# A change to a kernel

A Trainium2 kernel in raw Bass. Each change is traced through the code before it is run; then its result is given, and at the end why.

## The inputs

From the reference program:

~~~python
kernel_name = 'mk_sandwich_d2_jaxref_r8_7b5e5b'
~~~

The reference program's inputs, by name, type and shape:

~~~text
L0_attn_x: float32 [8, 256, 128]
L0_attn_w_qkv: float32 [384, 128]
L0_attn_w_out: float32 [128, 128]
L0_attn_b_out: float32 [128]
L0_attn_norm_g: float32 [1, 16, 1, 1]
L0_attn_norm_b: float32 [1, 16, 1, 1]
L0_ffn_Wqkv: float32 [6, 128, 3072]
L0_ffn_q_scale: float32 [6, 64]
L0_ffn_k_scale: float32 [6, 64]
L0_ffn_Wo: float32 [6, 1024, 128]
L0_ffn_ln_g: float32 [6, 128]
L0_ffn_ln_b: float32 [6, 128]
L0_ffn_W1: float32 [6, 128, 682]
L0_ffn_b1: float32 [6, 682]
L0_ffn_W2: float32 [6, 341, 128]
L0_ffn_b2: float32 [6, 128]
L1_attn_Wq: float32 [128, 128]
L1_attn_Wk: float32 [128, 128]
L1_attn_Wv: float32 [128, 128]
L1_attn_Wo: float32 [128, 128]
L1_attn_rel_emb: float32 [32, 16]
L1_ffn_gate_w: float32 [128, 8]
L1_ffn_gate_b: float32 [8]
L1_ffn_w1: float32 [8, 128, 512]
L1_ffn_b1: float32 [8, 512]
L1_ffn_w2: float32 [8, 512, 128]
L1_ffn_b2: float32 [8, 128]
~~~

## The kernel

This version passes the check below. Parts that the changes do not touch are left out, as marked.

~~~python
from contextlib import ExitStack
import concourse.bass as bass
from concourse import mybir
from concourse.alu_op_type import AluOpType as ALU
ACT = mybir.ActivationFunctionType
F32 = mybir.dt.float32
BF16 = mybir.dt.bfloat16
AX = mybir.AxisListType.X
P = 128
B, S, DIM, H = 8, 256, 128, 16
TOK = B * S
DEPTH = 6
ITEMS = DEPTH * B
DH = 64
PAIRS = H // 2
WIN = 32
NW = S // WIN
FF = int(DIM * 4 * 2 / 3)
# ... lines 19 to 34 left out
LN_S4 = LN_S3 + 3 * B
# ... lines 36 to 42 left out
JOBS = [job for y in range(4)
        for job in ((0, range(y, H, 4)), (1, range(y, H // 2, 4)), (1, range(H // 2 + y, H, 4)))]
NJ = len(JOBS)
LAG = 4
GATE_OPS, TAIL_OPS = 13, 6
def wait(eng, s, value):
    if not isinstance(value, int) or value > 0:
        eng.wait_ge(s, value)
def build(nc, a, out):
    ctx = ExitStack()
    with ctx:
        def sb(name, shape, dt=F32):
            return ctx.enter_context(nc.sbuf_tensor(name, shape, dt))
        def sem(name):
            return ctx.enter_context(nc.semaphore(name))
        bank = [ctx.enter_context(nc.psum_tensor(f"bank{i}", [P, 512], F32)) for i in range(3)]
        quad = ctx.enter_context(nc.psum_tensor("quad", [P, 4, 512], F32))
        sbank, obank = quad[:, 0:2, :], quad[:, 2:4, :]
        bank += [sbank[:, 0, :], sbank[:, 1, :]]
        lnbank = ctx.enter_context(nc.psum_tensor("lnbank", [P, 512], F32))
# ... lines 63 to 67 left out
        ident, onesm, blk = const("ident"), const("onesm"), const("blk")
        ident_bf = cbf[:, 0:P]
        maskv = cbf[:, P:].rearrange("p (r n) -> p r n", r=2)
        X = sb("X", [P, B, S])
        Z = sb("Z", [P, B, S])
        qk = sb("qk", [P, 16, 512])
# ... lines 74 to 97 left out
        qn = work[:, 1]
        t1 = work[:, 2]
        t2 = work[:, 3]
        rot = qk[:, 0:8, :]
# ... lines 102 to 108 stand in the diff
        hT = sb("hT", [P, 3, S])
        vflat = vp[:, :, :, :].rearrange("p w q n -> p (w q n)")
        qTf = qT[:, :, :].rearrange("p a t -> p (a t)")
        aoTf = aoT[:, :, :].rearrange("p a t -> p (a t)")
        kTf = kT[:, :, :].rearrange("p a t -> p (a t)")
# ... lines 114 to 120 left out
        bias = sb("bias", [P, H, S])
        sh = sb("sh", [P, 2, 512])
        px = sb("px", [P, 2, 512])
        pT = sb("pT", [P, 2, 512])
        ao = sb("ao", [P, 2, 512])
# ... lines 126 to 140 left out
        mw2 = [f[:, 0:NE * EF // 2].rearrange("p (e c n) -> p e c n", e=NE // 2, c=4) for f in (kTf, tabf)]
        relv = sb("relv", [WIN, H])
        uh = sb("uh", [H, 384])
        relu_dram = nc.dram_tensor("rel_by_distance", [H, 384], F32)
        s3w = wqk[:, 0:5 * P]
# ... lines 146 to 157 stand in the diff
        mb1 = sb("mb1", [P, NE, 4])
        mb2 = sb("mb2", [P, NE, DIM])
        s4xn = (t1[:, 0, :], lnt[:, :])
        s4x = ao[:, 0, :]
        s4xt = (t1[:, 1, :], aoTf[:, 0:512])
# ... lines 163 to 166 left out
        cmp1, cmp2, cmp3 = (ge[:, i, :].rearrange("p (i n) -> p i n", i=4) for i in range(3))
# ... lines 168 to 179 left out
        ld_tables = sem("ld_tables")
        ld_const, ld_x, ld_s1, ld_vec = sem("ld_const"), sem("ld_x"), sem("ld_s1"), sem("ld_vec")
        ld_qk = [[sem(f"ld_{n}{half}") for half in range(2)] for n in "qk"]
        ld_v = sem("ld_v")
        ld_o, ld_w1, ld_w2 = sem("ld_o"), sem("ld_w1"), sem("ld_w2")
        ld_s3, ld_s4, ld_gate = sem("ld_s3"), sem("ld_s4"), sem("ld_gate")
        rel_in = sem("rel_in")
        stored = sem("stored")
        vp_cleared = sem("vp_cleared")
        cleared, tab_done, masks_cast = sem("cleared"), sem("tab_done"), sem("masks_cast")
        ln_mean, ln_d, ln_sq, ln_var, ln_eps, ln_rstd, ln_wide, ln_done = (
            sem("ln_" + n) for n in ("mean", "d", "sq", "var", "eps", "rstd", "wide", "done"))
        s1 = {n: sem("s1_" + n) for n in ("wt", "wts", "xt", "x", "qkv", "sb", "kv", "sb2", "g", "bd", "u", "pr", "n2",
                                          "n2m", "nr", "rn", "qg", "o", "os", "y", "ys", "x1")}
        z_ready = sem("z_ready")
        xs_ready = sem("xs_ready")
        p_full, v_full, t_full = sem("p_full"), sem("v_full"), sem("t_full")
        v_even = [sem("v_even0"), sem("v_even1")]
        v_done, t_done = sem("v_done"), sem("t_done")
        sq_done, n2_raw, n2_done, rn_done = sem("sq_done"), sem("n2_raw"), sem("n2_done"), sem("rn_done")
        parts_done, sum_done, rot_done = sem("parts_done"), sem("sum_done"), sem("rot_done")
        sc_full, po_full, hd_full, ct_full = sem("sc_full"), sem("po_full"), sem("hd_full"), sem("ct_full")
        mx_done, sh_done, px_done = sem("mx_done"), sem("sh_done"), sem("px_done")
        seeded = sem("seeded")
        pt_full, pt_done = sem("pt_full"), sem("pt_done")
        ot_full, ot_done = sem("ot_full"), sem("ot_done")
# ... lines 206 to 213 stand in the diff
        s1bank = bank + [obank[:, 0, :], obank[:, 1, :], lnbank]
        def group(stream, j):
            return stream[:, 2 * j:2 * j + 2, :].rearrange("p b t -> p (b t)")
        block = ctx.enter_context(nc.Block())
        @block.sync
        def _(sp):
# ... lines 220 to 233 left out
            def load_qk(l, kind, half):
                lo = kind * H * DH + half * 512
                sp.dma_start(wqk[:, lo:lo + 512], a["L0_ffn_Wqkv"][l, :, lo:lo + 512]).then_inc(ld_qk[kind][half], 16)
# ... lines 237 to 255 left out
            for half, t in ((0, b1a), (1, b1g)):
                for c in range(3):
                    n = P if c < 2 else FFR
                    lo = half * FF + c * P
                    sp.dma_start(t[0:n, c, :], a["L0_ffn_b1"][:, lo:lo + n].rearrange("l p -> p l"), allow_slow_non_contiguous=True).then_inc(ld_vec, 16)
            sp.wait_ge(s3["ub"], 1)
# ... lines 262 to 268 left out
            def load_xs(t, b, odd):
                if t < B:
                    sp.wait_ge(ln_done, unit1(b // 2, 2) + 1)
                else:
                    wait(sp, z_ready, t + 1)
# ... lines 274 to 276 left out
            def spread_values(t, j, slot):
                w = 2 * j + 2 * slot
                for o in range(2):
                    rows = slice(64 * o + WIN * slot, 64 * o + WIN * slot + WIN)
# ... lines 281 to 342 left out
        def _(pe):
            def ln_mean_pe(src, w, u, b=lnbank):
                wait(pe, ln_done, u)
                nc.tensor.matmul(b[:, 0:w], onesm, src, start=True, stop=True).then_inc(ln_mean, 1)
            def ln_var_pe(w, u, b=lnbank):
                pe.wait_ge(ln_sq, u + 1)
                for i in range(w // P):
                    mm = nc.tensor.matmul(b[:, 2 * i:2 * i + 2], lnsq[:, i * P:i * P + P], onesm[:, 0:2], start=True, stop=True)
                mm.then_inc(ln_var, 1)
# ... lines 352 to 448 left out
            def projection(t, s, odd):
                r, half, kind = s // 4, (s // 2) % 2, s % 2
# ... lines 451 to 457 left out
                lo = kind * H * DH + half * 512
# ... lines 459 to 478 left out
            def scores(i, k):
# ... lines 480 to 482 left out
                for q in range(4):
                    for w in range(4):
                        lo = r * P + w * WIN
# ... lines 486 to 493 left out
            def turn_probs(i, k):
                pe.wait_ge(px_done, 4 * i + k + 1)
                wait(pe, ao_done, 4 * i + k)
# ... lines 497 to 499 left out
            def weigh(i, k):
# ... lines 501 to 504 left out
                wait(pe, ao_done, 4 * i + k)
                wait(pe, ot_done, 4 * i + k)
# ... lines 507 to 528 left out
            def hidden(i, c):
                if c == 0:
                    pe.wait_ge(ffn_in, i + 1)
                    pe.wait_ge(ld_w1, (i // B) * 16 + 16)
                else:
                    pe.wait_ge(h_done, 3 * i + c)
                n = P if c < 2 else FFR
                for half in range(2):
                    mm = nc.tensor.matmul(bank[2][0:n, half * S:half * S + S], w1[:, half * FF + c * P:half * FF + c * P + n],
                                          lnt[:, S:2 * S], start=True, stop=True)
                mm.then_inc(hd_full, 1)
            def contract(i):
                pe.wait_ge(h_done, 3 * i + 3)
                pe.wait_ge(ld_w2, (i // B) * 32 + 32)
                for c in range(3):
                    mm = nc.tensor.matmul(bank[2][:, 0:S], w2[:, c, :], hT[:, c, :], start=(c == 0), stop=(c == 2))
                mm.then_inc(ct_full, 1)
            def step(t, odd, p0, p1, p2, p3=True):
                i, f = t - 1, t - 2
                for s in range(8):
                    if p0:
                        projection(t, s, odd)
                    if s >= LAG and p0:
                        turn(t, s - LAG, s)
                    if s < LAG and p1:
# ... lines 554 to 561 stand in the diff
                        scores(t, 0)
                    if s in (2, 4, 6) and p1:
                        turn_out(i, s // 2 - 1)
                    if s == 0 and p2:
                        turn_out(f, 3)
                    if s % 2 == 0 and p1:
                        turn_probs(i, s // 2)
                    if s % 2 == 1 and p1:
                        weigh(i, s // 2)
                    if s in (3, 5, 7) and p0:
                        values(t, s // 2 - 1, odd)
                    if s == 1 and p1:
                        values(i, 3, 1 - odd)
                    if s == 0 and p2:
                        project_out(f)
                    if s == 1 and p2:
                        pe.wait_ge(xf_ready, f + 1)
# ... lines 579 to 584 stand in the diff
                        contract(f)
            pe.wait_ge(masks_cast, 1)
            pe.wait_ge(ln_done, LN_S2)
            nc.tensor.matmul(bank[3][:, :], ident_bf, maskv[:, 0, :], start=True, stop=True)
            nc.tensor.matmul(bank[4][:, :], ident_bf, maskv[:, 0, :], start=True, stop=True).then_inc(seeded, 1)
# ... lines 590 to 598 left out
            def project3(b, k, u):
                wait(pe, s3["part"], 2 * b + k)
                if k == 0:
                    pe.wait_ge(ln_done, u + 2)
                if k < 2:
                    for n in range(2):
                        mm = nc.tensor.matmul(lnbank[:, n * S:n * S + S], s3w[:, (2 * k + n) * P:(2 * k + n) * P + P], s3xn,
                                              start=True, stop=True)
                else:
                    for n in range(2):
                        mm = nc.tensor.matmul(lnbank[:, n * P:n * P + P], s3xn[:, n * P:n * P + P], s3w[:, 4 * P:5 * P],
                                              start=True, stop=True)
                mm.then_inc(s3["proj"], 1)
# ... lines 612 to 618 stand in the diff
                    pe.wait_ge(z_ready, b + (ITEMS + 1))
                    wait(pe, s3["v"], b)
                    ln_mean_pe(Z[:, b, :], S, u)
                if slot in (1, 4):
                    ln_var_pe(S, u + slot // 4)
                if slot in (2, 5):
                    ln_wide_pe(S, u + slot // 5)
                if slot == 3:
                    pe.wait_ge(x2_ready, b + 1)
# ... lines 628 to 650 stand in the diff
                        rows = slice(WIN * g, WIN * g + WIN)
# ... lines 652 to 692 stand in the diff
            for slot in range(9):
                prepare(0, slot, LN_S3)
            scores3(0, 0, 0)
            step3(0, 0, True, False)
            for b in range(1, B - 2, 2):
# ... lines 698 to 705 stand in the diff
            def norm_input(g, slot):
                if g < B // 2:
                    if slot == 1:
                        ln_mean_pe(group(X, g), 512, g + LN_S4)
                    if slot == 2:
                        ln_var_pe(512, g + LN_S4)
                    if slot == 3:
                        ln_wide_pe(512, g + LN_S4)
            def up(g, e, c):
                n = 4 * e + c
                wait(pe, s4["relu"], 4 * NE * g + n - 1)
                nc.tensor.matmul(bank[2 + n % 2][:, :], mw1[:, e, c * P:c * P + P], s4xn[g % 2], start=True,
                                 stop=True).then_inc(s4["hf"], 1)
            def down(g, e):
                pe.wait_ge(s4["relu"], 4 * NE * g + 4 * e + 4)
                wait(pe, s4["ofr"], NE * g + e - 1)
# ... lines 722 to 729 left out
            for g in range(B // 2):
                pe.wait_ge(ln_done, g + (LN_S4 + 1))
# ... lines 732 to 747 left out
        def _(act):
# ... lines 749 to 753 left out
            nc.scalar.copy(w1t, bank[1][:, :]).then_inc(s1["wts"], 1)
# ... lines 755 to 758 left out
            def visit1(j, k):
                one, two = s1bank[2 * j], s1bank[2 * j + 1]
                if k == 0:
                    act.wait_ge(s1["xt"], j + 1)
                    nc.scalar.copy(group(X, j), one[:, :]).then_inc(s1["x"], 1)
# ... lines 764 to 775 left out
                if k == 10:
                    act.wait_ge(s1["o"], j + 1)
                    for bb in range(2):
                        last = nc.scalar.activation(s1a[j][:, bb * 256:bb * 256 + 256], one[:, bb * 256:bb * 256 + 256],
# ... lines 780 to 795 left out
            def take_turned(i, c, s):
                r, half, kind = c // 4, (c // 2) % 2, c % 2
# ... lines 798 to 801 left out
                if kind == 0:
                    last = nc.scalar.copy(qT[:, pairs, r * P:r * P + P], src)
                else:
                    lo = WIN + r * P
                    last = nc.scalar.copy(kT[:, pairs, lo:lo + P], src)
# ... lines 807 to 815 left out
            def take_out(i, k):
                r, g = k // 2, k % 2
                act.wait_ge(ot_full, 4 * i + k + 1)
                if k == 0:
                    wait(act, po_full, i)
                nc.scalar.copy(aoT[:, 4 * g:4 * g + 4, r * P:r * P + P],
                               obank[:, 1, :].rearrange("p (a n) -> p a n", a=4)).then_inc(ot_done, 1)
            def gelu(i, c):
                n = P if c < 2 else FFR
                act.wait_ge(hd_full, 3 * i + c + 1)
                nc.scalar.activation(ge[0:n, c, :], bank[2][0:n, S:2 * S], ACT.Gelu,
                                     bias=b1g[0:n, c, bass.ds(i // B, 1)]).then_inc(ge_done, 1)
            def step(t, odd, p0, p1, p2, p3=True):
                i, f = t - 1, t - 2
                for s in range(8):
# ... lines 831 to 844 left out
                    if s == 1 and p2:
                        act.wait_ge(z1_done, f + 1)
                        nc.scalar.copy(xf[0:64, :], Z[0:64, f % B, :])
                        nc.scalar.copy(xf[64:P, 1:S], Z[64:P, f % B, 0:S - 1]).then_inc(xf_ready, 1)
# ... lines 849 to 871 left out
            def prepare(b, odd, slot, u):
                if slot in (0, 3):
                    ln_sq_act(S, u + slot // 3)
                if slot == 8:
                    act.wait_ge(s3["proj"], 3 * b + 3)
                    wait(act, s3["pv"], NJ * b - NJ)
# ... lines 878 to 917 stand in the diff
            step3(0, 0, True, False)
            for b in range(1, B - 2, 2):
# ... lines 920 to 926 stand in the diff
                if g < B // 2:
                    wait(act, s4["xt"], g)
                    nc.scalar.copy(s4x, group(X, g)).then_inc(s4["xc"], 1)
            def squares_out(g):
# ... lines 931 to 933 left out
            ln_sq_act(512, LN_S4)
            token_sources(0)
            for g in range(B // 2):
# ... lines 937 to 939 left out
                nc.scalar.copy(s4xt[g % 2], bank[1][:, :]).then_inc(s4["xts"], 1)
                act.wait_ge(s4["d"], GATE_OPS * g + 3)
                nc.scalar.activation(pe_[:, :, :], lh[:, :, :], ACT.Exp).then_inc(s4["ex"], 1)
                for n in range(4 * NE):
                    act.wait_ge(s4["hf"], 4 * NE * g + n + 1)
                    nc.scalar.activation(h1[:, (n // 4) % 2, n % 4, :], bank[2 + n % 2][:, :], ACT.Relu,
                                         bias=mb1[:, n // 4, n % 4:n % 4 + 1]).then_inc(s4["relu"], 1)
# ... lines 947 to 952 left out
        def _(dve):
            tt, red = nc.vector.tensor_tensor, nc.vector.tensor_reduce
            def ln_d_dve(src, w, u, b=lnbank):
                dve.wait_ge(ln_mean, u + 1)
                tt(lnd[:, 0:w], src, b[:, 0:w], ALU.subtract).then_inc(ln_d, 1)
            def ln_eps_dve(w, u, b=lnbank):
                dve.wait_ge(ln_var, u + 1)
                nc.vector.tensor_scalar(lnv[:, 0:w // P], b[:, 0:2 * (w // P)].rearrange("p (i o) -> p i o", o=2)[:, :, 0],
                                        1e-5, None, ALU.add).then_inc(ln_eps, 1)
            def ln_out_dve(dst, w, u, b=lnbank):
                dve.wait_ge(ln_wide, u + 1)
                tt(dst, lnd[:, 0:w], b[:, 0:w], ALU.mult).then_inc(ln_done, 1)
# ... lines 965 to 975 left out
            tt(uh[:, :], bank[2][0:H, 0:384], const("neg")[0:H, :], ALU.add).then_inc(s3["ub"], 1)
# ... lines 977 to 979 left out
            def eps1(j, n, b):
                dve.wait_ge(ln_var, unit1(j, n) + 1)
                nc.vector.tensor_scalar(s1lnv[:, j, :], b[:, 0:8].rearrange("p (i o) -> p i o", o=2)[:, :, 0],
                                        1e-5, None, ALU.add).then_inc(ln_eps, 1)
# ... lines 984 to 1027 left out
            def tables(k):
                scale = scales[:, k, :, :]
                tt(tab[:, :, 2 * k, :, :], rotc[:, 2 * k].unsqueeze(1).broadcast_to([P, DEPTH, 2, DH]),
                   scale.unsqueeze(2).broadcast_to([P, DEPTH, 2, DH]), ALU.mult)
                for lo, other in ((0, DH // 2), (DH // 2, 0)):
                    last = tt(tab[:, :, 2 * k + 1, :, lo:lo + DH // 2],
# ... lines 1034 to 1051 left out
            def heads(ap):
# ... lines 1053 to 1063 left out
            def norms(t, m):
                lo = square_of(2 * m)
                wait(dve, rn_done, 4 * t + m - 1)
                red(n2[:, m % 2, :], qk[:, lo:lo + 2, :].rearrange("p a (h d) -> p (a h) d", d=DH), AX, ALU.add).then_inc(n2_raw, 1)
            def by_pair(ap):
                return ap.rearrange("p (q o n) -> p o q n", o=2, n=DH)
            def shift_scores(i, k):
# ... lines 1071 to 1073 left out
                red(m, sc, AX, ALU.max).then_inc(mx_done, 1)
                dve.wait_ge(mx_done, 4 * i + k + 1)
                wait(dve, px_done, 4 * i + k - 1)
                tt(by_pair(sh[:, k % 2, :]), sc, m.unsqueeze(3).broadcast_to([P, 2, 4, DH]), ALU.subtract).then_inc(sh_done, 1)
# ... lines 1078 to 1083 left out
            def divide_out(i, k):
# ... lines 1085 to 1088 left out
                nc.vector.reciprocal(r, o[:, :, :, DH]).then_inc(rd_done, 1)
                dve.wait_ge(rd_done, 4 * i + k + 1)
                wait(dve, ot_full, 4 * i + k - 1)
                tt(by_pair(ao[:, b, :]), o[:, :, :, 0:DH], r.unsqueeze(3).broadcast_to([P, 2, 4, DH]),
                   ALU.mult).then_inc(ao_done, 1)
            def add_attention(i):
                dve.wait_ge(po_full, i + 1)
                z = Z[:, i % B, :]
                tt(z, z, bank[2][:, 0:S], ALU.add).then_inc(z1_done, 1)
            def scale_norm(i):
                l = bass.ds(i // B, 1)
                ln_out_dve(lnt[:, 0:S], S, LN_S2 + i, bank[2])
                dve.wait_ge(ln_done, i + (LN_S2 + 1))
                nc.vector.tensor_scalar(lnt[:, S:2 * S], lnt[:, 0:S], lng[:, l], lnb[:, l], ALU.mult, ALU.add).then_inc(ffn_in, 1)
            def gate(i, c):
# ... lines 1104 to 1106 left out
                nc.vector.scalar_tensor_tensor(out=hT[0:n, c, :], in0=bank[2][0:n, 0:S], scalar=b1a[0:n, c, l],
                                               in1=ge[0:n, c, :], op0=ALU.add, op1=ALU.mult).then_inc(h_done, 1)
            def add_feed_forward(i):
                dve.wait_ge(ct_full, i + 1)
                z = Z[:, i % B, :]
                nc.vector.scalar_tensor_tensor(out=z, in0=bank[2][:, 0:S], scalar=b2c[:, bass.ds(i // B, 1)], in1=z, op0=ALU.add,
                                               op1=ALU.add).then_inc(z_ready, 1)
            def step(t, odd, p0, p1, p2, p3=True):
                i, f = t - 1, t - 2
                for s in range(8):
                    if s == 0 and p3:
                        add_feed_forward(t - 3)
                    if s == 1 and p2:
                        add_attention(f)
                    if s == 3 and p2:
                        ln_eps_dve(S, LN_S2 + f, bank[2])
                    if s == 2 and p2:
                        ln_d_dve(xf[:, :], S, LN_S2 + f, bank[2])
                    if s == 7 and p2:
# ... lines 1126 to 1137 stand in the diff
                        seed(t, 0)
                    if s % 2 == 1 and p0:
                        norms(t, s // 2)
                    if s == 5 and p2:
                        gate(f, 0)
                    if s % 2 == 1 and p1:
# ... lines 1144 to 1154 left out
            def prepare(b, odd, slot, u):
# ... lines 1156 to 1160 left out
                if slot == 2:
                    ln_out_dve(lnt[:, 0:S], S, u)
                    dve.wait_ge(ln_done, u + 1)
                    tt(x, x, lnt[:, 0:S], ALU.add).then_inc(x2_ready, 1)
# ... lines 1165 to 1167 left out
                if slot == 5:
                    wait(dve, s3["v"], b)
                    ln_out_dve(s3xn, S, u + 1)
                if slot in (6, 7):
                    n = slot - 6
                    dve.wait_ge(s3["proj"], 3 * b + n + 1)
                    tt(s3part[:, n, :], lnbank[:, :], const("rope")[:, 512 * n:512 * n + 512], ALU.mult).then_inc(s3["part"], 1)
                    dve.wait_ge(s3["part"], 2 * b + n + 1)
                    if n == 0:
                        wait(dve, s3["qm"], b)
# ... lines 1178 to 1220 stand in the diff
            step3(0, 0, True, False)
            for b in range(1, B - 2, 2):
# ... lines 1223 to 1229 stand in the diff
            def norm_input(g, slot):
                if g < B // 2:
                    if slot == 0:
                        ln_d_dve(group(X, g), 512, g + LN_S4)
                    if slot == 1:
                        ln_eps_dve(512, g + LN_S4)
                    if slot == 2:
                        ln_out_dve(s4xn[g % 2], 512, g + LN_S4)
# ... lines 1238 to 1291 left out
            for g in range(B // 2):
# ... lines 1293 to 1300 left out
                for e in range(NE):
# ... lines 1302 to 1306 left out
                    wait(dve, s4["acc"], (NE - 1) * g + (max(e - 2, 1) if e >= 2 else 0))
# ... lines 1308 to 1314 left out
        def _(pool):
# ... lines 1316 to 1318 left out
            def rotate(t, m):
                pair = rot[:, 2 * m:2 * m + 2, :]
                lo = swapped_of(2 * m)
# ... lines 1322 to 1325 left out
                tt(direct, direct, swapped, ALU.add).then_inc(sum_done, 1)
# ... lines 1327 to 1333 left out
                tt(whole, whole, rn[:, m % 2, :].unsqueeze(2).broadcast_to([P, H, DH]), ALU.mult).then_inc(rot_done, 1)
# ... lines 1335 to 1358 left out
            nc.gpsimd.memset(qTf[:, 0:4 * H * WIN], 0.0)
            pool.wait_ge(ld_s3, 16 * 7)
            for k in (0, 2):
                src = s3w[:, k * P:k * P + P].rearrange("p (h o d) -> p h o d", o=2, d=HD // 2)
                dst = s3w[:, k * P + P:k * P + 2 * P].rearrange("p (h o d) -> p h o d", o=2, d=HD // 2)
                nc.gpsimd.tensor_scalar(dst[:, :, 0, :], src[:, :, 1, :], -1.0, None, ALU.mult)
                last = nc.gpsimd.tensor_copy(dst[:, :, 1, :], src[:, :, 0, :])
            last.then_inc(s3["w"], 1)
            def mask_q(b, odd):
                pool.wait_ge(s3["qk"], 2 * b + 1)
                wait(pool, s3["full"], 4 * b - 4)
                for r in range(2):
                    back = s3q.rearrange("p (r t) -> p r t", r=2)[:, r, ::-1]
                    last = tt(qm[:, odd, :, r * P:r * P + P], back.unsqueeze(1).broadcast_to([P, 4, P]),
                              const("headm").unsqueeze(2).broadcast_to([P, 4, P]), ALU.mult)
                last.then_inc(s3["qm"], 1)
            def step3(b, next_batch, batch_before):
                u = 3 * b + (LN_S3 + 1)
                if next_batch:
                    for n in range(2):
                        inverse_deviations(S, (u if batch_before else LN_S3 + 2) + n)
                    mask_q(b + 1, (b + 1) % 2)
                if batch_before:
# ... lines 1382 to 1394 left out
            for g in range(B // 2):
# ... lines 1396 to 1398 left out
                tt(acc[:, :], oms[:, 0, :], oms[:, 1, :], ALU.add).then_inc(s4["acc"], 1)
                if g + 1 < B // 2:
                    inverse_deviations(512, g + 1 + LN_S4)
                for e in range(2, NE):
                    pool.wait_ge(s4["om"], NE * g + e + 1)
                    pool.wait_ge(s4["acc"], (NE - 1) * g + e - 1)
                    tt(acc[:, :], acc[:, :], oms[:, e % 2, :], ALU.add).then_inc(s4["acc"], 1)
            root(B // 2 - 1)
def constants():
# ... lines 1408 to 1416 left out
    half = np.arange(0, DH, 2, dtype=f)
# ... lines 1418 to 1423 left out
    scale = base[None, :] ** power[:, None]
    scale = np.concatenate([scale, scale], -1).astype(f)
# ... lines 1426 to 1450 left out
    hidden = np.where((key > q) | (key < q - WIN), -1e30, 0.0)
# ... lines 1452 to 1455 left out
    first[0:WIN] = np.tile(own_first(np.where(key < 0, -1e30, hidden)), (1, PAIRS))
# ... lines 1457 to 1477 left out
~~~

## The check

Each version is built for the chip and then run in the instruction-level simulator with its race detector on. The run must end, and the outputs must be finite and agree with the reference within bounds. A version can fail by a data race, a semaphore race, a deadlock, NaN or inf, wrong values, a read of memory that it has not written, or a refusal by the build. The simulator fills memory that was never written with NaN and refuses most reads of bytes that still belong to an earlier tile.

## Change 1, to the kernel above

~~~diff
--- before.py
+++ after.py
@@ -102,7 +102,7 @@
         qT = sb("qT", [P, PAIRS, S])
         kT = sb("kT", [P, PAIRS, KW])
         vp = sb("vp", [P, NW, PAIRS, VB])
-        mx = sb("mx", [P, 2, PAIRS])
+        mx = sb("mx", [P, 3, PAIRS])
         rd = sb("rd", [P, 2, PAIRS])
         aoT = sb("aoT", [P, PAIRS, S])
         ge = sb("ge", [P, 3, S])
@@ -146,12 +146,15 @@
         s3wo = wv[:, 0:4 * P].rearrange("p (g n) -> p g n", g=4)
         s3xn = t1[:, 0, 0:S]
         s3part = qn
-        dn, rdn = (sb(n, [P, 2, 4]) for n in ("dn", "rdn"))
+        dn, rdn = (sb(n, [P, 2, 2, 2, 4]) for n in ("dn", "rdn"))
         s3q, s3k = t1[:, 1, 0:S], (t1[:, 1, S:2 * S], t1[:, 0, S:2 * S])
         qm = rotf[:, 0:8 * S].rearrange("p (o y t) -> p o y t", o=2, y=4)
         vs = qTf[:, 0:4 * H * WIN].rearrange("p (o i h n) -> p o i h n", o=2, i=2, h=H)
         s3ot = aoTf[:, 0:4 * S].rearrange("p (y t) -> p y t", y=4)
         s3y = aoTf[:, 4 * S:5 * S]
+        s3px = (px[:, 0, :], px[:, 1, :], ao[:, 0, :])
+        s3sh = (sh[:, 0, :], sh[:, 1, :], ao[:, 1, :])
+        s3raw = [t.rearrange("p c t -> p (c t)")[:, 0:2 * S] for t in (ge[:, :, :], hT[:, :, :])]
         mw1 = vflat[:, 0:NE * EF].rearrange("p (e f) -> p e f", e=NE)
         gw = sb("gw", [P, NE])
         gb = sb("gb", [P, NE])
@@ -206,8 +209,8 @@
         o_full, rd_done, ao_done = sem("o_full"), sem("rd_done"), sem("ao_done")
         z1_done, xf_ready, ffn_in = sem("z1_done"), sem("xf_ready"), sem("ffn_in")
         ge_done, h_done = sem("ge_done"), sem("h_done")
-        s3 = {n: sem("s3_" + n) for n in ("w", "proj", "part", "qk", "qm", "v", "full", "add", "mx", "px", "pn", "rdn",
-                                          "ptf", "pts", "pv", "ot", "y", "ys", "u", "ub")}
+        s3 = {n: sem("s3_" + n) for n in ("w", "proj", "part", "qk", "qm", "v", "full", "mx", "px", "rdn", "raw",
+                                          "rdw", "ptf", "pts", "pv", "ot", "y", "ys", "u", "ub")}
         x2_ready, x3_ready = sem("x2_ready"), sem("x3_ready")
         s4 = {n: sem("s4_" + n) for n in ("gate", "xc", "xt", "xts", "d", "ex", "hf", "relu", "of", "ofr", "om", "acc",
                                           "ysq", "t", "rs", "out")}
@@ -554,8 +557,8 @@
                         turn(i, s + 8 - LAG, s, not p0)
                     if s == 4 and p2:
                         ln_wide_pe(S, LN_S2 + f, bank[2])
-                    if s in (5, 6) and p2:
-                        hidden(f, s - 5)
+                    if s == 6 and p2:
+                        hidden(f, 1)
                     if s in (0, 2, 4) and p1:
                         scores(i, s // 2 + 1)
                     if s == 6 and p0:
@@ -579,6 +582,8 @@
                         ln_mean_pe(xf[:, :], S, LN_S2 + f, bank[2])
                     if s == 2 and p2:
                         ln_var_pe(S, LN_S2 + f, bank[2])
+                    if s == 5 and p2:
+                        hidden(f, 0)
                     if s == 6 and p2:
                         hidden(f, 2)
                     if s == 7 and p2:
@@ -612,7 +617,7 @@
             def out3(b):
                 pe.wait_ge(s3["ot"], 2 * b + 2)
                 for g in range(4):
-                    mm = nc.tensor.matmul(lnbank[:, 0:S], s3wo[:, g, :], s3ot[:, g, :], start=(g == 0), stop=(g == 3))
+                    mm = nc.tensor.matmul(lnbank[:, S:2 * S], s3wo[:, g, :], s3ot[:, g, :], start=(g == 0), stop=(g == 3))
                 mm.then_inc(s3["y"], 1)
             def prepare(b, slot, u):
                 if slot == 0:
@@ -628,23 +633,24 @@
                     ln_mean_pe(X[:, b, :], S, u + 1)
                 if slot in (6, 7, 8):
                     project3(b, slot - 6, u)
-            def finish(b, slot, u, after_v):
-                if slot == 9:
-                    pe.wait_ge(s3["v"], b + 3 if after_v else B)
+            def finish(b, slot, u):
+                if slot == 8:
+                    wait(pe, s3["part"], min(2 * b + 4, 2 * B))
                     pe.wait_ge(ln_done, u)
                     out3(b)
+                if slot == 9:
+                    pe.wait_ge(s3["ys"], b + 1)
+                    wait(pe, s3["v"], min(b + 2, B))
+                    ln_mean_pe(s3y, S, u)
                 if slot == 10:
-                    pe.wait_ge(s3["ys"], b + 1)
-                    ln_mean_pe(s3y, S, u)
+                    ln_var_pe(S, u)
                 if slot == 11:
-                    ln_var_pe(S, u)
-                if slot == 12:
                     ln_wide_pe(S, u)
             def scores3(b, odd, y):
                 if y == 0:
                     pe.wait_ge(s3["qk"], 2 * b + 2)
                     pe.wait_ge(s3["qm"], b + 1)
-                wait(pe, s3["add"], NJ * b + 3 * y)
+                wait(pe, s3["mx"], NJ * b + 3 * y)
                 for r in range(2):
                     w = P * (r + 1)
                     for g in range(4):
@@ -652,41 +658,59 @@
                         mm = nc.tensor.matmul(quad[:, g, P * r:P * r + w], qm[rows, odd, y, r * P:r * P + P],
                                               s3k[odd][rows, 0:w], start=True, stop=True)
                 mm.then_inc(s3["full"], 1)
-            def attend(b, odd, m):
-                if 2 <= m <= NJ + 1:
-                    n = m - 2
-                    pe.wait_ge(s3["pn"], NJ * b + n + 1)
-                    wait(pe, s3["pts"], NJ * b + n)
-                    for q in range(4):
-                        mm = nc.tensor.transpose(bank[2][:, q * P:q * P + P], px[:, n % 2, q * P:q * P + P], ident)
-                    mm.then_inc(s3["ptf"], 1)
-                if m >= 3:
-                    n = m - 3
-                    r, heads = JOBS[n]
-                    y = n // 3
-                    pe.wait_ge(s3["pts"], NJ * b + n + 1)
-                    if n == 0:
-                        pe.wait_ge(s3["v"], b + 1)
-                    if n in (0, 6):
-                        wait(pe, s3["ot"], 2 * b - 1 + n // 6)
-                    lo = (y % 2) * S + r * P
-                    for kb in range(r + 1):
-                        for x, h in enumerate(heads):
-                            row, q = WIN * (h // 4), x * (r + 1) + kb
-                            mm = nc.tensor.matmul(bank[y // 2][row:row + WIN, lo:lo + P], vs[:, odd, kb, h, :],
-                                                  pT[:, n % 2, q * P:q * P + P], start=(kb == 0), stop=(kb == r))
-                    mm.then_inc(s3["pv"], 1)
+            def turn3(n):
+                pe.wait_ge(s3["px"], n + 1)
+                wait(pe, s3["pts"], n)
+                for q in range(4):
+                    mm = nc.tensor.transpose(bank[2][:, q * P:q * P + P], s3px[n % 3][:, q * P:q * P + P], ident)
+                mm.then_inc(s3["ptf"], 1)
+            def weigh3(n):
+                b, m = n // NJ, n % NJ
+                r, heads = JOBS[m]
+                y = m // 3
+                pe.wait_ge(s3["pts"], n + 1)
+                if m == 0:
+                    pe.wait_ge(s3["v"], b + 1)
+                if m in (0, 6):
+                    wait(pe, s3["ot"], 2 * b - 1 + m // 6)
+                lo = (y % 2) * S + r * P
+                for kb in range(r + 1):
+                    for x, h in enumerate(heads):
+                        row, q = WIN * (h // 4), x * (r + 1) + kb
+                        mm = nc.tensor.matmul(bank[y // 2][row:row + WIN, lo:lo + P], vs[:, b % 2, kb, h, :],
+                                              pT[:, n % 2, q * P:q * P + P], start=(kb == 0), stop=(kb == r))
+                mm.then_inc(s3["pv"], 1)
+            def spread_inverses(b, half):
+                pe.wait_ge(s3["rdn"], 2 * b + half + 1)
+                pe.wait_ge(s3["raw"], 2 * b + half + 1)
+                for y in range(2):
+                    for r in range(2):
+                        lo = y * S + r * P
+                        for g in range(4):
+                            mm = nc.tensor.matmul(bank[half][WIN * g:WIN * g + WIN, lo:lo + P],
+                                                  rdn[:, half, y, r, g:g + 1].broadcast_to([P, WIN]), ident, start=True, stop=True)
+                mm.then_inc(s3["rdw"], 1)
             def step3(b, odd, next_batch, batch_before):
                 u = 3 * b + (LN_S3 + 1)
-                for m in range(NJ + 3):
-                    attend(b, odd, m)
+                for m in range(NJ if next_batch else NJ + 4):
+                    n = NJ * b + m
+                    if 2 <= n <= NJ * B + 1:
+                        turn3(n - 2)
+                    if 3 <= n <= NJ * B + 2:
+                        weigh3(n - 3)
                     if next_batch:
                         prepare(b + 1, m, u if batch_before else LN_S3 + 2)
                     if batch_before:
-                        finish(b - 1, m, u + 2 if next_batch else u, next_batch)
+                        finish(b - 1, m, u + 2 if next_batch else u)
+                    if m == 3 and batch_before:
+                        spread_inverses(b - 1, 1)
+                    if m == 9:
+                        spread_inverses(b, 0)
+                    if m == 15:
+                        spread_inverses(b, 1)
                     if m in (2, 5, 8):
                         scores3(b, odd, m // 3 + 1)
-                    if m == NJ + 2 and next_batch:
+                    if m == NJ - 1 and next_batch:
                         scores3(b + 1, 1 - odd, 0)
             pe.wait_ge(ld_s3, 16 * 7)
             pe.wait_ge(s3["w"], 1)
@@ -698,8 +722,8 @@
                 step3(b, 1, True, True)
                 step3(b + 1, 0, True, True)
             step3(B - 1, 1, False, True)
-            for slot in range(9, 13):
-                finish(B - 1, slot, LN_S4 - 1, False)
+            for slot in range(8, 12):
+                finish(B - 1, slot, LN_S4 - 1)
             pe.wait_ge(ld_gate, 64)
             pe.wait_ge(ld_s4, 16 * (NE + 1))
             pe.wait_ge(x3_ready, B)
@@ -878,40 +902,50 @@
                     nc.scalar.copy(vs[:, odd, :, :, 0:HD], lnbank[:, 0:2 * P].rearrange("p (i h d) -> p i h d", i=2, h=H))\
                         .then_inc(s3["v"], 1)
             def finish(b, slot, u):
+                if slot == 8:
+                    act.wait_ge(s3["y"], b + 1)
+                    nc.scalar.copy(s3y, lnbank[:, S:2 * S]).then_inc(s3["ys"], 1)
                 if slot == 9:
-                    act.wait_ge(s3["y"], b + 1)
-                    nc.scalar.copy(s3y, lnbank[:, 0:S]).then_inc(s3["ys"], 1)
-                if slot == 10:
                     ln_sq_act(S, u)
-            def attend(b, m):
-                if 2 <= m <= NJ + 1:
-                    act.wait_ge(s3["ptf"], NJ * b + m - 1)
-                    wait(act, s3["pv"], NJ * b + m - 3)
-                    nc.scalar.copy(pT[:, m % 2, :], bank[2][:, :]).then_inc(s3["pts"], 1)
-                if m < NJ:
-                    r, heads = JOBS[m]
-                    w = P * (r + 1)
-                    act.wait_ge(s3["mx"], NJ * b + m + 1)
-                    wait(act, s3["ptf"], NJ * b + m - 1)
-                    for n in range(len(heads)):
-                        last = nc.scalar.activation(px[:, m % 2, n * w:n * w + w], sh[:, m % 2, n * w:n * w + w], ACT.Exp,
-                                                    bias=mx[:, m % 2, n:n + 1], accum_out=dn[:, m % 2, n:n + 1])
-                    last.then_inc(s3["px"], 1)
-            def take_out3(b, odd, n):
-                act.wait_ge(s3["pv"], NJ * b + 6 * n + 6)
-                wait(act, s3["y"], b)
-                nc.scalar.copy(aoTf[:, 512 * n:512 * n + 512].rearrange("p (c t) -> p c t", c=4),
-                               bank[n][:, :].rearrange("p (c t) -> p c t", c=4)[:, :, ::-1]).then_inc(s3["ot"], 1)
+            def take_turned3(n):
+                act.wait_ge(s3["ptf"], n + 1)
+                wait(act, s3["pv"], n - 1)
+                nc.scalar.copy(pT[:, n % 2, :], bank[2][:, :]).then_inc(s3["pts"], 1)
+            def exps3(b, m):
+                n = NJ * b + m
+                r, heads = JOBS[m]
+                w = P * (r + 1)
+                act.wait_ge(s3["mx"], n + 1)
+                wait(act, s3["ptf"], n - 2)
+                if m in (0, 6):
+                    wait(act, s3["rdn"], 2 * b - 1 + m // 6)
+                for x, h in enumerate(heads):
+                    g = h // 4
+                    last = nc.scalar.activation(s3px[n % 3][:, x * w:x * w + w], s3sh[n % 3][:, x * w:x * w + w], ACT.Exp,
+                                                bias=mx[:, n % 3, x:x + 1], scale=-1.0,
+                                                accum_out=dn[:, m // 6, (m // 3) % 2, r, g:g + 1])
+                last.then_inc(s3["px"], 1)
+            def take_raw(b, half):
+                act.wait_ge(s3["pv"], NJ * b + 6 * half + 6)
+                wait(act, s3["ot"], 2 * b - 1 + half)
+                nc.scalar.copy(s3raw[half].rearrange("p (c t) -> p c t", c=4),
+                               bank[half][:, :].rearrange("p (c t) -> p c t", c=4)[:, :, ::-1]).then_inc(s3["raw"], 1)
             def step3(b, odd, next_batch, batch_before):
                 u = 3 * b + (LN_S3 + 1)
-                for m in range(NJ + 3):
-                    attend(b, m)
+                for m in range(NJ if next_batch else NJ + 3):
+                    n = NJ * b + m
+                    if batch_before:
+                        finish(b - 1, m, u + 2 if next_batch else u)
                     if next_batch:
                         prepare(b + 1, 1 - odd, m, u if batch_before else LN_S3 + 2)
-                    if batch_before:
-                        finish(b - 1, m, u + 2 if next_batch else u)
-                    if m in (10, 14):
-                        take_out3(b, odd, m // 14)
+                    if m < NJ:
+                        exps3(b, m)
+                    if 2 <= n <= NJ * B + 1:
+                        take_turned3(n - 2)
+                    if m == 2 and batch_before:
+                        take_raw(b - 1, 1)
+                    if m in (8, 14):
+                        take_raw(b, m // 14)
             act.wait_ge(s3["w"], 1)
             for slot in range(9):
                 prepare(0, 0, slot, LN_S3)
@@ -920,7 +954,7 @@
                 step3(b, 1, True, True)
                 step3(b + 1, 0, True, True)
             step3(B - 1, 1, False, True)
-            for slot in range(9, 13):
+            for slot in range(8, 12):
                 finish(B - 1, slot, LN_S4 - 1)
             act.wait_ge(ld_gate, 64)
             def token_sources(g):
@@ -1126,12 +1160,13 @@
                         gate(f, 2)
                     if p0:
                         parts(t, s)
-                    if s == 4 and p2:
-                        scale_norm(f)
                     if s == 6 and p2:
                         gate(f, 1)
                     if s in (0, 2, 4) and p1:
                         shift_scores(i, s // 2 + 1)
+                    if s == 4 and p2:
+                        scale_norm(f)
+                    if s in (0, 2, 4) and p1:
                         seed(i, s // 2 + 1)
                     if s == 6 and p0:
                         shift_scores(t, 0)
@@ -1178,43 +1213,53 @@
                     tt((s3q, s3k[odd])[n], s3part[:, n, 0:S], s3part[:, n, S:2 * S], ALU.add).then_inc(s3["qk"], 1)
             def finish(b, slot, u):
                 x = X[:, b, :]
+                if slot == 9:
+                    ln_d_dve(s3y, S, u)
                 if slot == 10:
-                    ln_d_dve(s3y, S, u)
+                    ln_eps_dve(S, u)
                 if slot == 11:
-                    ln_eps_dve(S, u)
-                if slot == 12:
                     ln_out_dve(lnt[:, 0:S], S, u)
                     dve.wait_ge(ln_done, u + 1)
                     tt(x, x, lnt[:, 0:S], ALU.add).then_inc(x3_ready, 1)
-            def attend(b, m):
-                r, hs = JOBS[m]
+            def shift3(b, m):
+                n = NJ * b + m
+                r, heads = JOBS[m]
                 w = P * (r + 1)
                 dve.wait_ge(s3["full"], 4 * b + m // 3 + 1)
-                wait(dve, s3["px"], NJ * b + m - 1)
-                part = sh[:, m % 2, :].rearrange("p (h n) -> p h n", n=w)
-                groups = (slice(0, 4), slice(0, 2), slice(2, 4))[m % 3]
-                tt(part, quad[:, groups, P * r:P * r + w], bias[:, hs[0]:hs[-1] + 1:4, S - w:S], ALU.add).then_inc(s3["add"], 1)
-                dve.wait_ge(s3["add"], NJ * b + m + 1)
-                red(mx[:, m % 2, 0:len(hs)], part, AX, ALU.max, negate=True).then_inc(s3["mx"], 1)
-            def normalise3(b, m):
-                r, hs = JOBS[m]
-                n = len(hs)
-                dve.wait_ge(s3["px"], NJ * b + m + 1)
-                nc.vector.reciprocal(rdn[:, m % 2, 0:n], dn[:, m % 2, 0:n]).then_inc(s3["rdn"], 1)
-                dve.wait_ge(s3["rdn"], NJ * b + m + 1)
-                part = px[:, m % 2, :].rearrange("p (h n) -> p h n", h=n)
-                tt(part, part, rdn[:, m % 2, 0:n].unsqueeze(2).broadcast_to([P, n, P * (r + 1)]), ALU.mult).then_inc(s3["pn"], 1)
+                wait(dve, s3["px"], n - 2)
+                for x, h in enumerate(heads):
+                    last = nc.vector.tensor_tensor_reduce(out=s3sh[n % 3][:, x * w:x * w + w], in0=quad[:, h // 4, P * r:P * r + w],
+                                                          in1=bias[:, h, S - w:S], scale=-1.0, scalar=3e38, op0=ALU.add,
+                                                          op1=ALU.min, accum_out=mx[:, n % 3, x:x + 1])
+                last.then_inc(s3["mx"], 1)
+            def invert(b, half):
+                dve.wait_ge(s3["px"], NJ * b + 6 * half + 6)
+                wait(dve, s3["rdw"], 2 * b - 1 + half)
+                flat = [t[:, half].rearrange("p y r g -> p (y r g)") for t in (rdn, dn)]
+                nc.vector.reciprocal(flat[0], flat[1]).then_inc(s3["rdn"], 1)
+            def divide3(b, half):
+                dve.wait_ge(s3["rdw"], 2 * b + half + 1)
+                wait(dve, s3["y"], b)
+                tt(aoTf[:, 512 * half:512 * half + 512].rearrange("p (c t) -> p c t", c=4),
+                   s3raw[half].rearrange("p (c t) -> p c t", c=4),
+                   bank[half][:, :].rearrange("p (c t) -> p c t", c=4)[:, :, ::-1], ALU.mult).then_inc(s3["ot"], 1)
             def step3(b, odd, next_batch, batch_before):
                 u = 3 * b + (LN_S3 + 1)
-                for m in range(NJ + 3):
+                for m in range(NJ if next_batch else NJ + 4):
                     if m < NJ:
-                        attend(b, m)
-                    if 1 <= m <= NJ:
-                        normalise3(b, m - 1)
+                        shift3(b, m)
+                    if m == 2 and batch_before:
+                        invert(b - 1, 1)
+                    if m in (8, 14):
+                        invert(b, m // 14)
                     if next_batch:
                         prepare(b + 1, 1 - odd, m, u if batch_before else LN_S3 + 2)
                     if batch_before:
                         finish(b - 1, m, u + 2 if next_batch else u)
+                    if m == 3 and batch_before:
+                        divide3(b - 1, 1)
+                    if m in (9, 15):
+                        divide3(b, m // 15)
             dve.wait_ge(rel_in, 16)
             for slot in range(9):
                 prepare(0, 0, slot, LN_S3)
@@ -1223,7 +1268,7 @@
                 step3(b, 1, True, True)
                 step3(b + 1, 0, True, True)
             step3(B - 1, 1, False, True)
-            for slot in range(9, 13):
+            for slot in range(8, 12):
                 finish(B - 1, slot, LN_S4 - 1)
             dve.wait_ge(ld_gate, 64)
             dve.wait_ge(x3_ready, B)
~~~

### Trace

1. The hunks in order.
- `mx` grows to [P,3,8].
- `dn`, `rdn` become [P,2,2,2,4]. New aliases: `s3px` (px0, px1, ao0), `s3sh` (sh0, sh1, ao1), `s3raw` (ge, hT, 512 columns each).
- Semaphores: add, pn removed; raw, rdw added.
- PE stage 2: `hidden(f,0)` moves later in s==5.
- `out3` writes `lnbank[:,S:2S]`; PE `finish` moves to slots 8..11 with part and v waits; `scores3` waits on mx.
- PE `turn3`, `weigh3`, `spread_inverses` (bank 0/1); `step3` runs 12 or 16 slots.
- ACT `exps3`, `take_turned3`, `take_raw`.
- DVE `scale_norm` moves after `shift_scores`.
- DVE `shift3` (`tensor_tensor_reduce`), `invert`, `divide3`.

2. Stage 2. `hidden(f,0)` still waits `ffn_in >= i+1` and precedes `hidden(f,1)`. At s==4 DVE now needs `scores(i,3)` before `scale_norm`. PE issues `ln_wide_pe` and then `scores(i,3)` in s==4, and needs `ffn_in` only at the end of s==5. The waits of `scores` and `weigh` are partly left out; the printed ones form no cycle.

3. Arithmetic. `s3sh = -(quad+bias)`, and the min with start value 3e38 gives `mx = -max`. Exp with scale -1 and bias `mx` gives exp(s - max). JOBS[m]: m%3==0 is r=0, g=0..3; m%3==1 is r=1, g=0,1; m%3==2 is r=1, g=2,3. Each half therefore fills all 16 entries of `dn[:,half]` before `invert`, which waits `px >= 12b+6half+6`. Widths are 4×128 or 2×256 = 512. The spread has lhsT [128,32] of `rdn` and rhs `ident`, so out[j,t] = rdn[t] on rows 32g, columns y*256+r*128: the layout of `weigh3`. `take_raw` and `divide3` reverse each 128 chunk alike. Each spread matmul is a single start/stop write to its own quadrant and columns.

4. Operands. `tensor_tensor_reduce` and `divide3` each take one PSUM input; all operands start at partition 0; fp32. Whether the build accepts a step-0 stationary operand, the Trainium skill does not say; this stays open.

5. Three-slot ring. `shift3` n=3 waits `px>=1`: exps 0 has finished with slot 0 of `s3sh` and `mx`. `exps3` n=3 waits `ptf>=1`: transpose 0 has read `s3px[0]`. `take_turned3(2)` waits `pv>=1`, which frees pT slot 0. `turn3(n)` waits `pts>=n` for bank 2. `scores3(0,·,1)` waits `mx>=3`, incremented by the last reader of `quad`; `scores3(b+1,·,0)` waits 12b+12. The ring holds.

6. Banks 0/1. Half 0, b=1: weigh n=12..17, `take_raw` (`pv>=18`), spread (`raw>=3`, `rdn>=3`), `divide3` (`rdw>=3`), ot=3. The next write is weigh n=24, waiting `ot>=3`. Half 1: weigh n=18 waits `ot>=2`, which is `divide3(0,1)`. `take_raw(1,0)` waits `ot>=1`, the last reader of `s3raw[0]`. `invert(1,0)` waits `rdw>=1`; `exps3(1,0)` waits `rdn>=1`. `divide3(1,0)` waits `y>=1`, after `out3(0)` read `s3ot`. These chains close.

7. Cycles? Middle step b: PE m=3 does turn3, weigh3(n=12b), prepare, `spread(b-1,1)`. Spread needs ACT m=2 `take_raw` (`pv>=12b`, from PE m=2) and DVE m=2 `invert`. PE m=9: weigh3(m=6) waits `divide3(b-1,1)` of DVE m=3; `spread(b,0)` needs ACT and DVE m=8. DVE m=9 `divide3(b,0)` waits `y>=b`, from `out3(b-1)` at PE m=8. ACT m=8 `finish` waits on that y; PE reaches it through `project3` k=2 (`part>=2b+4`, DVE m=7). PE m=9 waits `v>=b+1`, given at ACT m=8 of the step before. Last step: spread(7,1) at m=15 needs raw=16 and rdn=16 from m=14. No cycle.

8. lnbank in slots 8 and 9 of `step3(b)`. The call is `finish(b-1,…)`, so inside it b means the earlier batch. Take `step3(1)`: `prepare(2)` and `finish(0)`.
- PE m=8: `project3(2,2)` writes `lnbank[:,0:256]`, proj=9. Then `out3(0)` writes `lnbank[:,256:512]`, y=1.
- ACT m=8: `finish(0,8)` waits `y>=1`, copies `s3y`, ys=1. Then `prepare(2,…,8)` waits `proj>=9`, reads `lnbank[:,0:2*P]` into `vs`, v=3. This read follows `out3` through the y wait, so slot 8 is ordered.
- PE m=9: `pe.wait_ge(s3["ys"], b+1)` is ys>=1; `wait(pe, s3["v"], min(b+2,B))` is v>=2. Then `ln_mean_pe(s3y,S,u)` writes `b[:,0:w]` = `lnbank[:,0:256]`.

9. Is v>=2 the right count? v counts copies: batch 0 gives 1 (`weigh3` waits `v>=b+1`), batch 1 gives 2 in `step3(0)`, batch 2 gives 3 in `step3(1)`. So v>=2 was met a whole step earlier. The removed line waited `b+3 if after_v else B`, which is 3 here, the copy that reads these bytes.

10. Does another wait cover it? At PE m=9, n=21: `turn3(19)` waits `px>=20` (ACT `exps3` m=7) and `pts>=19` (`take_turned3(18)`). ACT order in m=8 is finish, prepare, exps3, `take_turned3(n-2)` with n=20, which is `take_turned3(18)` and raises pts to 19. So pts>=19 comes from ACT m=8, issued after the `vs` copy. `weigh3(18)` also waits `pts>=19`. The ordering therefore passes through a later instruction on ACT's queue. The Trainium skill, "PSUM — Partial Sum Buffer", states that ScalarE's queue is strict FIFO and that an increment attached to an engine instruction fires on its completion; the `vs` copy runs on the same datapath ahead of it. The suspicion of steps 8 and 9 closes by `wait(pe, s3["pts"], n)`, resting on that order. In the last step no prepare runs and `v>=8` is exact.

11. `s3y` and the slot-8 waits. `finish(0,8)` waits `part>=4` where the slot-7 read of the whole lnbank is part=6; `project3(2,2)` just before waits `part>=2*2+2=6`, which covers it. `ln_done>=u` with u+2 frees the prior norm. ACT rewrites `s3y` after y, which follows that `ln_done`. Next step's slot-0 `ln_mean_pe` waits `ln_done>=u`: `step3(2)` has u=LN_S3+7, and `finish(0)` used unit LN_S3+6, giving 7. Consistent.

12. `vs` reuse. `prepare(b+1)` at m=8 waits `pv>=12(b+1)-12=12b`, the last weigh of batch b-1, same parity. `mask_q` and qk waits are unchanged in meaning.

13. Aliases across stages. `ge`, `hT`, `ao` are first written at `take_raw(0,0)` and n=2, after `prepare` waited `z_ready>=ITEMS+1+b`; the meaning of that count lies in lines left out. Stage 4: ACT `token_sources(0)` writes `s4x = ao[:,0,:]`, now `s3px[2]`, last read by `turn3(95)` (95%3=2). ACT earlier waited `ptf>=96` in `take_turned3(95)`. `cmp1..3` in `ge` are DVE writes after `x3_ready>=8`, downstream of `divide3(7,·)`.

14. `dn` accumulation. Each `accum_out` column is written by one activation per half; `exps3` ordering against `invert` was closed in step 6. `shift3` writes `mx` columns and `s3sh` slices that are disjoint within a job.

15. Weighing. No fault is certain. The riskiest access is `ln_mean_pe(s3y,…)` overwriting `lnbank[:,0:256]` with a v count one short; it is closed by the `pts>=n` wait in `turn3` at m=9, through ACT's queue order. Next are the step-0 stationary operand and `tensor_tensor_reduce` at build, both open. The forecast is a pass.

Verdict before the run: it passes the check (chance of passing: 66 in 100).

### Result

The version passed the check. It also gave the right result on a Trainium2 chip.

## Why change 1 passed

A near version failed with a data race:

~~~text
PsumBankConflict: PSUM bank conflict (core 0): DVE READ(quad) and the earlier PE WRITE(quad) both use PSUM bank 3, partitions 0-31, and nothing orders them: the earlier instruction is PE instruction #17412 and engine DVE is only synchronized with PE instructions through #17411.
Prior Instruction I-22735 :  PE Matmult out=[dt.float32@quad_set+128:[[2048, 128], [1, 256]]] in=[dt.float32@qk_set+6912:[[8192, 32], [1, 256]], dt.float32@qk_set+128:[[8192, 32], [1, 128]]] start_tensor_calc=True stop_tensor_calc=True tile_size=(32, 128) tile_position=(0, 0) 
[cut]
~~~

From that version to this one (the hunks that bear on the fault; 6 others are left out):

~~~diff
--- before.py
+++ after.py
@@ -647,20 +647,21 @@
                 if slot == 11:
                     ln_wide_pe(S, u)
-            def scores3(b, odd, y, r):
-                if y == 0 and r == 0:
+            def scores3(b, odd, y):
+                if y == 0:
                     pe.wait_ge(s3["qk"], 2 * b + 2)
                     pe.wait_ge(s3["qm"], b + 1)
-                wait(pe, s3["mx"], NJ * b + 3 * y - (0 if r else 2))
-                w = P * (r + 1)
-                for g in range(4):
-                    rows = slice(WIN * g, WIN * g + WIN)
-                    mm = nc.tensor.matmul(quad[:, g, P * r:P * r + w], qm[rows, odd, y, r * P:r * P + P],
-                                          s3k[odd][rows, 0:w], start=True, stop=True)
+                wait(pe, s3["mx"], NJ * b + 3 * y)
+                for r in range(2):
+                    w = P * (r + 1)
+                    for g in range(4):
+                        rows = slice(WIN * g, WIN * g + WIN)
+                        mm = nc.tensor.matmul(quad[:, g, P * r:P * r + w], qm[rows, odd, y, r * P:r * P + P],
+                                              s3k[odd][rows, 0:w], start=True, stop=True)
                 mm.then_inc(s3["full"], 1)
             def turn3(n):
                 pe.wait_ge(s3["px"], n + 1)
-                wait(pe, s3["pts"], n - 1)
+                wait(pe, s3["pts"], n)
                 for q in range(4):
-                    mm = nc.tensor.transpose(turned[n % 2][:, q, :], s3px[n % 3][:, q * P:q * P + P], ident)
+                    mm = nc.tensor.transpose(bank[2][:, q * P:q * P + P], s3px[n % 3][:, q * P:q * P + P], ident)
                 mm.then_inc(s3["ptf"], 1)
             def weigh3(n):
@@ -696,10 +697,4 @@
                     if 2 <= n <= NJ * B + 1:
                         turn3(n - 2)
-                    if m in (0, 3, 6, 9):
-                        scores3(b, odd, m // 3, 1)
-                    if m in (1, 4, 7):
-                        scores3(b, odd, m // 3 + 1, 0)
-                    if m == 10 and next_batch:
-                        scores3(b + 1, 1 - odd, 0, 0)
                     if 3 <= n <= NJ * B + 2:
                         weigh3(n - 3)
@@ -714,9 +709,13 @@
                     if m == 15:
                         spread_inverses(b, 1)
+                    if m in (2, 5, 8):
+                        scores3(b, odd, m // 3 + 1)
+                    if m == NJ - 1 and next_batch:
+                        scores3(b + 1, 1 - odd, 0)
             pe.wait_ge(ld_s3, 16 * 7)
             pe.wait_ge(s3["w"], 1)
             for slot in range(9):
                 prepare(0, slot, LN_S3)
-            scores3(0, 0, 0, 0)
+            scores3(0, 0, 0)
             step3(0, 0, True, False)
             for b in range(1, B - 2, 2):
@@ -1227,10 +1226,10 @@
                 r, heads = JOBS[m]
                 w = P * (r + 1)
-                dve.wait_ge(s3["full"], 8 * b + 2 * (m // 3) + r + 1)
-                wait(dve, s3["px"], n - 1)
+                dve.wait_ge(s3["full"], 4 * b + m // 3 + 1)
+                wait(dve, s3["px"], n - 2)
                 for x, h in enumerate(heads):
-                    last = nc.vector.tensor_tensor_reduce(out=sh[:, n % 2, x * w:x * w + w], in0=quad[:, h // 4, P * r:P * r + w],
+                    last = nc.vector.tensor_tensor_reduce(out=s3sh[n % 3][:, x * w:x * w + w], in0=quad[:, h // 4, P * r:P * r + w],
                                                           in1=bias[:, h, S - w:S], scale=-1.0, scalar=3e38, op0=ALU.add,
-                                                          op1=ALU.min, accum_out=mx[:, n % 2, x:x + 1])
+                                                          op1=ALU.min, accum_out=mx[:, n % 3, x:x + 1])
                 last.then_inc(s3["mx"], 1)
             def invert(b, half):
~~~

The most exposed place is `quad`, which `scores3` writes on PE and `shift3` reads on DVE. The rule comes from the Trainium skill, "PSUM — Partial Sum Buffer": two engines must be kept apart per bank and quadrant, even on disjoint columns. The message applies the same rule.

Here `scores3` writes both `r` for all four banks, raises `full` once, and first does `wait(pe, s3["mx"], NJ * b + 3 * y)`. That count is reached only after the last `shift3` of the group before. `shift3` waits `full >= 4 * b + m // 3 + 1`. Writes and reads alternate, and `turn3` stays in `bank[2]`.

The near version split `scores3` by `r`. For b=0, y=0, r=1 its wait was `mx >= 0`, which `wait` skips. `shift3(0, 0)` waited only `full >= 1`, the r=0 writes. So the r=1 matmul into `quad[:, 0, 128:384]` was unordered against DVE's read of `quad[:, 0, 0:128]`: disjoint columns, one bank. The message fits: its matmul writes `quad_set+128` with 256 columns, and `quad` follows three banks, so g=0 is bank 3. DVE is synchronized "through #17411", one instruction earlier. The reader is cut from the message; `shift3(0, 0)` is the likely one.

The trace in hindsight. Step 5 decided it: "`scores3(0,·,1)` waits `mx>=3`, incremented by the last reader of `quad`".

Step 10 holds: in `step3(1)` ACT m=8 has n=12+8=20, so it issues `take_turned3(18)`, pts=19, after the `vs` copy.

Step 13 is false in one detail: `take_raw(0,0)` writes only `s3raw[0]`, which is `ge`; `hT` is first written by `take_raw(0,1)`, at m=2 of `step3(1)`. That is later still, so the step's conclusion does not change.

The pass settles step 4 and step 15: the build accepts the broadcast `rdn` stationary operand and `tensor_tensor_reduce`. It also shows the checker accepts the lnbank order through `pts`. Steps 2 and 13 rested on left-out lines.

To carry over. When matmuls into a multi-bank PSUM tensor are rescheduled or split by column range, check for each bank that every PE write is ordered against every DVE or ACT read of that bank, since disjoint columns do not separate them. A reader's wait on the count of one column range's writes does not cover the other range's later writes into the same bank.
